# Patch embedding, attention, top-2 expert routing, shared expert and feed-forward

A Trainium2 kernel in raw Bass, and a series of changes to it. Each change is traced through the code, then its result is given.

Five engine programs (sp, act, gpsimd, vector, tensor) run side by side, and semaphores alone order their shared buffers. The first phase walks 16 groups of four token tiles: sp loads images into two alternating `xb` buffers, act and dve prepare them, and pe multiplies them by `wp` into `bank[0]`. Per-image attention goes through the block-diagonal `a_bd`, pool supplies the inverse standard deviations with a power of `neghalf`, and `gates` and `ranks` give each token its two experts and its row positions before pool scatters rows to `z_rows`. The second phase runs tiles of 256 rows through the expert weights chosen by `ejc`. The third gathers two expert rows per token, adds the shared expert, and applies the last feed-forward layers.

## The inputs

The reference program's inputs, by name, type and shape:

~~~text
x: float32 [128, 3, 224, 224]
L0_tok_W: float32 [128, 2352]
L0_tok_b: float32 [128]
L0_tok_class_token: float32 [1, 128]
L0_tok_pos_embed: float32 [65, 128]
L0_attn_W_c: float32 [256, 128]
L0_ffn_ln_in_g: float32 [128]
L0_ffn_ln_in_b: float32 [128]
L0_ffn_router_w: float32 [128, 16]
L0_ffn_router_b: float32 [16]
L0_ffn_ew1: float32 [16, 128, 512]
L0_ffn_eb1: float32 [16, 512]
L0_ffn_ew2: float32 [16, 512, 128]
L0_ffn_eb2: float32 [16, 128]
L0_ffn_sw1: float32 [128, 256]
L0_ffn_sb1: float32 [256]
L0_ffn_sw2: float32 [256, 128]
L0_ffn_sb2: float32 [128]
L0_ffn_ff_ln_g: float32 [128]
L0_ffn_ff_ln_b: float32 [128]
L0_ffn_ff_w1: float32 [128, 512]
L0_ffn_ff_b1: float32 [512]
L0_ffn_ff_w2: float32 [512, 128]
L0_ffn_ff_b2: float32 [128]
~~~

## The kernel

This version passes the check below. Parts that the changes do not touch are left out, as marked.

~~~python
from contextlib import ExitStack
import numpy as np
import concourse.bass as bass
from concourse import mybir
F32 = mybir.dt.float32
F32R = mybir.dt.float32r
BF16 = mybir.dt.bfloat16
U32 = mybir.dt.uint32
I32 = mybir.dt.int32
ALU = mybir.AluOpType
ACT = mybir.ActivationFunctionType
AX = mybir.AxisListType
P = 128
D = 128
BATCH, CH, IMG, PATCH = 128, 3, 224, 28
NP = IMG // PATCH
SEQ = NP * NP
KROWS = CH * PATCH
PATCH_TILES = BATCH * SEQ // P
TILES = PATCH_TILES + 1
GT = 4
GTOK = GT * P
GIMG = GTOK // SEQ
GROUPS = PATCH_TILES // GT
TOKENS = TILES * P
E, DH, DS = 16, 512, 256
EC, SC = DH // P, DS // P
TOPK = 2
TEMP = 0.7
SHARED = 0.25
EPS = 1e-5
EROWS = 256
EH = EROWS // P
CAP = -(-TOKENS // EROWS) * EROWS + EROWS
EXPERT_TILES = (TOKENS * TOPK + E * (EROWS - 1)) // EROWS
SPARE_TILES = EXPERT_TILES - TOKENS * TOPK // EROWS
ZROWS = E * CAP + SPARE_TILES * EROWS
MAIN = 21
BLOCKS = ((0, 32), (32, 64), (64, KROWS))
EXTRA = PATCH - MAIN
W_TILES = -(-MAIN // 4)
FOURTH = 96
DVE_GAPS = [(0, 0), (0, 2), (0, 4), (1, 4), (1, 6), (1, 0), (1, 2)]
POOL_GAPS = [(0, 1), (0, 3), (0, 5), (0, 6), (0, 7), (1, 3), (1, 5), (1, 7), (1, 1)]
assert MAIN == len(BLOCKS) * EXTRA and MAIN % 4 == 1
QUADS = MAIN // 4
UNITS = QUADS + 1
HALVES = 2
HTOK, HIMG = GTOK // HALVES, GIMG // HALVES
N_LOADS = 18
C_ID, C_MASK, C_CLS, C_KEEP, C_IOTA, C_PREF, C_BASE, C_TILE = 0, 128, 192, 193, 194, 210, 338, 354
C_END = C_TILE + 1
# ... lines 53 to 57 left out
V_LG, V_LB, V_FG, V_FB, V_TB = V_FB2 + 1, V_FB2 + 2, V_FB2 + 3, V_FB2 + 4, V_FB2 + 5
V_END = V_TB + 1
# ... lines 60 to 72 left out
def build(nc, consts, x, tok_w, tok_b, cls_tok, pos, w_c, ln_g, ln_b, r_w, r_b, ew1, eb1, ew2, eb2,
          sw1, sb1, sw2, sb2, f_g, f_b, fw1, fb1, fw2, fb2, out):
    with ExitStack() as ctx:
        def sb(name, shape, dt=F32):
            return ctx.enter_context(nc.sbuf_tensor(name, shape, dt))
        def sem(name):
            return ctx.enter_context(nc.semaphore(name))
        def dram(name, shape, dt=F32):
            return nc.dram_tensor(name, shape, dt, kind="Internal").ap()
# ... lines 82 to 90 left out
        ones = sb("ones", [P, P], BF16)
        neghalf = sb("neghalf", [P, 2 * GT])
        spare = sb("spare", [P, 1])
        cols = sb("cols", [P, V_END])
# ... lines 95 to 105 left out
        XCOLS = GIMG * NP * IMG
        XZ = XCOLS // 4
# ... lines 108 to 113 left out
        def carve(n):
            carved[0] += n
            assert carved[0] <= 2 * XCOLS
            return region[:, carved[0] - n:carved[0]]
        W = EC * P
# ... lines 119 to 149 left out
        def tm(name):
            return sb(name, [P, GT, D])
# ... lines 152 to 160 left out
        s_t = sb("s_t", [P, GT, SEQ])
        a_bd = tm("a_bd")
        h2 = tm("h2")
        z = [tm(f"z{u}") for u in range(2)]
# ... lines 165 to 199 left out
        one_e = sb("one_e", [P, E])
        cum = sb("cum", [P, E])
        cmp = sb("cmp", [P, E])
        ejt = sb("ejt", [P, 2])
        tj = sb("tj", [P, 1])
        ejc = sb("ejc", [1, EXPERT_TILES], I32)
        rowj = sb("rowj", [1, EXPERT_TILES], I32)
        tail = sb("tail", [1, E], I32)
        zeros = sb("zeros", [P, EH * D])
        zsrc = zeros[:, :].rearrange("p (h d) -> p h d", h=EH)
        bank = [ctx.enter_context(nc.psum_tensor(f"bank{i}", [P, 512], F32)) for i in range(8)]
        def tiles_of(b, w=D):
            return bank[b][:, 0:GT * w].rearrange("p (t d) -> p t d", t=GT)
        pa = bank[0]
        t1, t2, s_ps, t3 = tiles_of(2), bank[3], tiles_of(1), bank[5]
        c_ps, w_ps, t4, t5 = bank[2], bank[3], tiles_of(4), bank[5]
        l_ps = bank[6][:, 0:GT * E].rearrange("p (t e) -> p t e", t=GT)
        p_ps = bank[7][:, 0:(GT + 1) * E].rearrange("p (t e) -> p t e", t=GT + 1)
        w_laid, pads_zeroed = sem("w_laid"), sem("pads_zeroed")
        ld_id, ld_const, ld_w = sem("ld_id"), sem("ld_const"), sem("ld_w")
        memset_done, neghalf_set, dve_setup = sem("memset_done"), sem("neghalf_set"), sem("dve_setup")
        cls_var, cls_rstd, xcls_ready = sem("cls_var"), sem("cls_rstd"), sem("xcls_ready")
        setup_t, wp_t = sem("setup_t"), sem("wp_t")
        cols_ready, xclsT_ready = sem("cols_ready"), sem("xclsT_ready")
        xact_ready, block_moved, xunit_used = sem("xact_ready"), sem("block_moved"), sem("xunit_used")
        gap_zeroed_dve, gap_zeroed_pool = sem("gap_zeroed_dve"), sem("gap_zeroed_pool")
        wp_ready = sem("wp_ready")
        x_loaded = [[sem(f"x_loaded{k}{u}") for u in range(HALVES)] for k in range(2)]
        hF_ready, t1_done, h_ready = sem("hF_ready"), sem("t1_done"), sem("h_ready")
        var1_ready, rstd1_ready, xh_ready, vp_ready = sem("var1_ready"), sem("rstd1_ready"), sem("xh_ready"), sem("vp_ready")
        t2_done, xT_ready, s_done, smax_ready = sem("t2_done"), sem("xT_ready"), sem("s_done"), sem("smax_ready")
        e_ready, a_ready, t3_done, aT_ready = sem("e_ready"), sem("a_ready"), sem("t3_done"), sem("aT_ready")
        c_done, cT_ready, w_done, th_ready = sem("c_done"), sem("cT_ready"), sem("w_done"), sem("th_ready")
        t4_done, var2_ready, rstd2_ready, z_ready = sem("t4_done"), sem("var2_ready"), sem("rstd2_ready"), sem("z_ready")
        r_ready, t5_done, hT_ready, l_done = sem("r_ready"), sem("t5_done"), sem("hT_ready"), sem("l_done")
        rs_ready = sem("rs_ready")
        gate_ready, gexp_ready, m2_ready, p_done, pos_ready = (
            sem("gate_ready"), sem("gexp_ready"), sem("m2_ready"), sem("p_done"), sem("pos_ready"))
        dve_step = sem("dve_step")
        r_free, hT_free = sem("r_free"), sem("hT_free")
        z_free = [sem(f"z_free{u}") for u in range(2)]
# ... lines 241 to 264 left out
        A_STEPS, R_STEPS = 7, 16
        FF_BANK = (0, 5, 1, 2)
        DVE_STEPS, DVE_STEPS3 = A_STEPS + R_STEPS, 3
        def bc(ap, shape):
            return ap.to_broadcast(shape)
        def groups(eng, first, last, body):
            assert (last - first) % 2 == 0
            with eng.Fori(0, (last - first) // 2) as i:
                for j in range(first, first + 2):
                    body(i * 2 + j, j % 2, i + j // 2)
        def one(body, g):
            body(g, g % 2, g // 2)
        def plain(eng):
            eng.sem_inc(wait_carried, 1)
        def col(n):
            return cols[:, n:n + 1]
        def half(k, u):
            return xb[k].rearrange("p (u t x) -> p u t x", u=HALVES, x=PATCH)[:, u]
        def block_parts(k, u, n):
# ... lines 284 to 286 left out
            return buf[FOURTH:P, :, n * EXTRA:(n + 1) * EXTRA], buf[lo:hi, :, MAIN:PATCH]
        def zero_gap(eng, g, b, done):
            w = XCOLS // GIMG
            eng.memset(xb[g][2 * 32:FOURTH, b * w:(b + 1) * w], 0.0).then_inc(done, 1)
        def units_before(g, u):
            return g * (HALVES * UNITS) + u * UNITS
# ... lines 293 to 302 left out
        def _(sp):
            def load_x(g, k, u):
                for b in range(u * HIMG, (u + 1) * HIMG):
                    if isinstance(g, int) and g < 2:
                        for eng_zeroed, order in ((gap_zeroed_dve, DVE_GAPS), (gap_zeroed_pool, POOL_GAPS)):
                            if (g, b) in order:
                                sp.wait_ge(eng_zeroed, order.index((g, b)) + 1)
                    dst = xb[k][0:KROWS].rearrange("p (b n w) -> p b n w", b=GIMG, n=NP)[:, b]
                    for c in range(CH):
                        src = x[bass.ds(g * GIMG + b, 1), c].rearrange("o (n y) w -> y (o n) w", y=PATCH)
                        sp.dma_start(dst[c:KROWS:CH], src).then_inc(x_loaded[k][u], 16)
            def reload_x(g, k, u):
                sp.wait_ge(xact_ready, units_before(g - 2, u + 1))
                load_x(g, k, u)
            def stores(r, k, h, nt=GT):
                tile = r * GT - GT if nt == GT else PATCH_TILES
                sp.wait_ge(hT_ready, r + 1)
                sp.dma_start(ht_dram[:, bass.ds(tile, nt)],
                             hT[:, 0:nt * P].rearrange("p (t c) -> p t c", t=nt)).then_inc(hT_free, 16)
                sp.wait_ge(r_ready, r + 1)
                sp.dma_start(r_dram[:, bass.ds(tile, nt)], rr[:, 0:nt]).then_inc(r_free, 16)
            sp.dma_start(cst[:, :], consts).then_inc(ld_id, 16)
            sp.dma_start(wnat, tok_w.rearrange("h (c y x) -> h c y x", c=CH, y=PATCH)).then_inc(ld_w, 16)
            load_x(0, 0, 0)
            load_x(0, 0, 1)
            load_x(1, 1, 0)
            load_x(1, 1, 1)
            sp.wait_ge(memset_done, 1)
            for s in range(2, SPARE_TILES):
                at = E * CAP + s * EROWS
                sp.dma_start(z_rows[at:at + EROWS].rearrange("(h p) d -> p h d", p=P), zsrc).then_inc(spare_zeroed, 16)
            def step(g, k, h, nt=GT):
                reload_x(g + 2, k, 0)
                stores(g - 1, 1 - k, h - 1 + k, nt)
                reload_x(g + 2, k, 1)
            reload_x(2, 0, 0)
            reload_x(2, 0, 1)
            step(1, 1, 0, nt=1)
            for g in range(2, GROUPS - 2):
                one(step, g)
            one(stores, GROUPS - 3)
            one(stores, GROUPS - 2)
            one(stores, GROUPS - 1)
            one(stores, GROUPS)
            zero_tails(sp, 0)
            def expert_weights(j, n):
                ex = sp.value_load(ejc[0:1, bass.ds(j, 1)], min_val=0, max_val=E - 1)
                sp.wait_ge(w1l_ready, j - 3) if n >= 4 else None
                sp.dma_start(w1b[n % 4], ew1[bass.ds(ex, 1)].rearrange("o d h -> d (o h)")).then_inc(w1_loaded[n % 4], 16)
                sp.wait_ge(down_done, j - 3) if n >= 4 else None
                sp.dma_start(w2b[n % 4], ew2[bass.ds(ex, 1)].rearrange("o (c p) d -> p (o c) d", p=P))\
                  .then_inc(w2_loaded[n % 4], 16)
            def first_row(j):
                return sp.value_load(rowj[0:1, bass.ds(j, 1)], min_val=0, max_val=ZROWS - EROWS)
            def expert_rows(j, n, row=None):
                row = first_row(j) if row is None else row
                sp.wait_ge(tin_done, j - 3) if n >= 4 else None
                sp.dma_start(zin[n % 4], z_rows[bass.ds(row, EROWS)].rearrange("(h p) d -> p h d", p=P))\
                  .then_inc(zin_loaded[n % 4], 16)
            def expert_loads(j, n):
                expert_rows(j, n)
                expert_weights(j, n)
# ... lines 365 to 393 left out
            def load_ht(q, k, n, nt=GT):
                sp.wait_ge(u_done, n)
                sp.dma_start(ht3[k][:, 0:nt * P].rearrange("p (t c) -> p t c", t=nt),
                             ht_dram[:, bass.ds(q * GT, nt)]).then_inc(ht_loaded[k], 16)
# ... lines 398 to 407 left out
            def step3(q, k, h):
                store_out(q)
                load_ht(q + 5, (k + 5) % 2, q * 6 + 12)
            for q in range(2, 5):
                load_ht(q, q % 2, SC * (q - 1))
            groups(sp, 0, GROUPS - 6, step3)
            one(step3, GROUPS - 6)
            store_out(GROUPS - 5)
            load_ht(GROUPS, 0, (GROUPS - 5) * 6 + 12, 1)
# ... lines 417 to 421 left out
        def _(act):
            loads = [(vecs[V_EB1:V_EB2], eb1.rearrange("e (c p) -> (e c) p", p=P)),
# ... lines 424 to 431 left out
                     (rb[:, :], r_b.partition_broadcast(P))]
            assert len(loads) == N_LOADS
            for dst, src in loads:
                act.dma_start(dst, src).then_inc(ld_const, 16)
            act.wait_ge(ld_w, 16)
            act.wait_ge(pads_zeroed, 1)
            for c in range(1, CH):
                act.activation(wlaid[:, c:KROWS:CH], wnat[:, c, :, 0:MAIN], ACT.Copy).then_inc(w_laid, 1)
            for b in range(W_TILES):
                n = min(4, MAIN - 4 * b)
                act.wait_ge(wp_t, b + 1)
                act.activation(wp[:, 4 * b:4 * b + n].rearrange("p x h -> p (x h)"), bank[b][:, 0:n * P], ACT.Copy)\
                   .then_inc(wp_ready, 1)
# ... lines 445 to 450 left out
            def copy_units(g, k, lo, hi):
                for n in range(lo, hi):
                    u, i = divmod(n, UNITS)
                    for j in range(len(BLOCKS)):
                        if 4 * i <= j * EXTRA < 4 * i + 4:
                            act.wait_ge(block_moved, g * (HALVES * len(BLOCKS)) + (u * len(BLOCKS) + j + 1))
                    if n >= UNITS or not (isinstance(g, int) and g == 0):
                        act.wait_ge(xunit_used, units_before(g, u - 1) + (i + 1))
# ... lines 459 to 465 left out
            def take_patch(g):
                act.wait_ge(xunit_used, units_before(g, HALVES))
                act.activation(hF[:, :], pa[:, :], ACT.Identity, bias=col(V_TB)).then_inc(hF_ready, 1)
# ... lines 469 to 473 left out
            def take_z(g, k, h, nt=GT):
                if not (isinstance(g, int) and g == 0):
                    act.wait_ge(hT_free, g * 16)
                act.wait_ge(t5_done, g + 1)
                act.activation(hT[:, 0:nt * P], t5[:, 0:nt * P], ACT.Identity, scale=col(V_LG), bias=col(V_LB))\
                   .then_inc(hT_ready, 1)
            def take_r(g, k, h, nt=GT):
                if not (isinstance(g, int) and g == 0):
                    act.wait_ge(r_free, g * 16)
                act.wait_ge(rs_ready, g + 1)
                for t in range(nt):
                    ins = act.activation(rr[:, t], h2[:, t], ACT.Identity, scale=rs1[:, t:t + 1], bias=rs2[:, t:t + 1])
                ins.then_inc(r_ready, 1)
            def take_s(g):
                act.wait_ge(smax_ready, g + 1)
                act.activation(s_t[:, :, :], s_t[:, :, :], ACT.Exp).then_inc(e_ready, 1)
            def route_b(g, nt=GT):
                act.wait_ge(gate_ready, g + 1)
                act.activation(d18[:, 0:nt], d18[:, 0:nt], ACT.Exp, scale=1.0 / TEMP).then_inc(gexp_ready, 1)
            def take_a(g):
                act.wait_ge(t3_done, g + 1)
                act.activation(aT[:, :], t3[:, :], ACT.Copy).then_inc(aT_ready, 1)
            def take_c(g):
                act.wait_ge(c_done, g + 1)
                act.activation(cT[:, :], c_ps[:, :], ACT.Copy).then_inc(cT_ready, 1)
            def take_w(g, nt=GT):
                act.wait_ge(w_done, g + 1)
                act.activation(th[:, 0:nt * P], w_ps[:, 0:nt * P], ACT.Tanh, scale=0.5).then_inc(th_ready, 1)
            def body(g, k, h, ahead=2, nt=GT):
                def high(lo, hi):
                    if ahead:
                        copy_units(g + 1, 1 - k, lo, hi)
                def high_next(lo, hi):
                    if ahead > 1:
                        copy_units(g + 2, k, lo, hi)
                high(4, 5)
                take_x(g)
                high(5, 7)
                take_s(g)
                high(7, 9)
                take_a(g)
                high(9, 10)
                take_c(g)
                take_z(g, k, h, nt)
                high(10, 12)
                take_r(g, k, h, nt)
                route_b(g, nt)
                if ahead:
                    take_patch(g + 1)
                high_next(0, 1)
                take_w(g + 1)
                high_next(1, 4)
            take_w(0, 1)
            copy_units(0, 0, 0, HALVES * UNITS)
            copy_units(1, 1, 0, 1)
            take_patch(0)
            copy_units(1, 1, 1, 4)
            body(0, 0, 0, nt=1)
            groups(act, 1, GROUPS - 3, body)
            one(body, GROUPS - 3)
            body(GROUPS - 2, 0, GROUPS // 2 - 1, ahead=1)
            body(GROUPS - 1, 1, GROUPS // 2 - 1, ahead=0)
            one(take_z, GROUPS)
            one(take_r, GROUPS)
            route_b(GROUPS)
            zero_tails(act, E // 2)
            def take_in(j, n):
                act.wait_ge(h2l_ready, j - 1) if n > 1 else None
                act.wait_ge(tin_done, j + 1)
                act.activation(h2T[n % 2], bank[0][:, 0:EROWS], ACT.Identity, scale=col(V_LG), bias=col(V_LB))\
                   .then_inc(h2T_ready, 1)
            def silus(j, n, ahead=True):
                ex = act.value_load(ejc[0:1, bass.ds(j, 1)], min_val=0, max_val=E - 1)
                bias = [cols[:, bass.ds(ex * EC + c, 1)] for c in range(EC)]
                for c in range(EC):
                    if c == 2 and ahead:
                        take_in(j + 1, n + 1)
                    act.wait_ge(up_done, j * EC + c + 1)
                    act.activation(ehT[n % 2][:, c], bank[1 + c][:, 0:EROWS], ACT.Silu, bias=bias[c])\
                       .then_inc(eh_ready, 1)
            act.wait_ge(tab_ready, 1)
            act.wait_ge(memset_done, 1)
            act.wait_ge(neghalf_set, 1)
            act.activation(spare[:, :], neghalf[:, 0:1], ACT.Silu)
            take_in(0, 0)
            for j in range(4):
                silus(j, j)
            with act.Fori(1, EXPERT_TILES // 4 - 1) as i:
                act.activation(spare[:, :], neghalf[:, 0:1], ACT.Silu)
                for n in range(4):
                    silus(i * 4 + n, 4 + n)
            for j in range(EXPERT_TILES - 4, EXPERT_TILES):
                silus(j, j, ahead=j + 1 < EXPERT_TILES)
            def silu3(n, b, dst, bias, w):
                act.wait_ge(u_done, n + 1)
                act.activation(dst[:, 0:w], bank[b][:, 0:w], ACT.Silu, bias=bias).then_inc(u_used, 1)
            def sh_silu(q, n, nt=GT):
                for c in range(SC):
                    silu3(n + c, (4 + c) % 3, shs[:, c], col(V_SB1 + c), nt * P)
            def sh_out(q, nt=GT):
                act.wait_ge(shd_done, q + 1)
                act.activation(shF[:, 0:nt * P], bank[3][:, 0:nt * P], ACT.Identity, scale=SHARED, bias=sb2q[:, 0:1])\
                   .then_inc(shF_ready, 1)
# ... lines 577 to 581 left out
            def ff_silu(q, n, nt=GT):
                for c in range(EC):
                    silu3(n + c, FF_BANK[c], ffs[:, c], col(V_FB1 + c), nt * P)
            def ff_out(q, nt=GT):
                act.wait_ge(ffd_done, q + 1)
                act.activation(oF[:, 0:nt * P], bank[4][:, 0:nt * P], ACT.Identity, bias=col(V_FB2)).then_inc(oF_ready, 1)
            def ht_high(q, k, h, nt=GT):
                act.wait_ge(ht_loaded[k], h * 16 + 16)
                act.activation(hth[:, 0:nt * P], ht3[k][:, 0:nt * P], ACT.Copy).then_inc(hth_ready, 1)
# ... lines 591 to 597 left out
            def step3(q, k, h, sh3=GT, sh2=GT, z1=GT, now=GT, n=None):
                n = q * 6 + 6 if n is None else n
                if sh3:
                    ht_high(q + 3, 1 - k, h + (k + 3) // 2, sh3)
                ff_silu(q, n, now)
                if sh2:
                    sh_out(q + 2, sh2)
                if z1:
                    z_in(q + 1, z1)
                ff_out(q, now)
                if sh3:
                    sh_silu(q + 3, n + 4, sh3)
            groups(act, 0, GROUPS - 4, step3)
            one(step3, GROUPS - 4)
            step3(GROUPS - 3, 1, GROUPS // 2 - 2, sh3=1)
            last = (GROUPS - 3) * 6 + 12
            step3(GROUPS - 2, 0, GROUPS // 2 - 1, sh3=0, sh2=1, n=last)
            step3(GROUPS - 1, 1, GROUPS // 2 - 1, sh3=0, sh2=0, z1=1, n=last + EC)
            step3(GROUPS, 0, GROUPS // 2, sh3=0, sh2=0, z1=0, now=1, n=last + 2 * EC)
        @block.gpsimd
        def _(pool):
            pool.memset(neghalf[:, :], -0.5).then_inc(neghalf_set, 1)
            pool.wait_ge(neghalf_set, 1)
            for n in range(8):
                zero_gap(pool, *POOL_GAPS[n], gap_zeroed_pool)
            pool.wait_ge(wp_t, W_TILES)
            zero_gap(pool, *POOL_GAPS[8], gap_zeroed_pool)
            pool.wait_ge(gap_zeroed_pool, len(POOL_GAPS))
            def rstd(var_ready, n, dst, var, ready):
                pool.wait_ge(var_ready, n)
                pool.tensor_tensor(dst, var, neghalf[:, 0:var.shape[1]], ALU.pow).then_inc(ready, 1)
            pool.wait_ge(memset_done, 1)
            for u in range(2):
                at = E * CAP + u * EROWS
                pool.dma_start(z_rows[at:at + EROWS].rearrange("(h p) d -> p h d", p=P), zsrc).then_inc(z_free[u], 16)
            rstd(cls_var, 1, rstd1[:, 0:1], var1[:, 0:1], cls_rstd)
            def scatter(r, k, nt=GT):
                pool.wait_ge(z_ready, r + 1)
                pool.wait_ge(pos_ready, r + 1)
                plain(pool)
                for t in range(nt):
                    for s in range(TOPK):
                        n = t * TOPK + s
                        pool.indirect_dma_start(z_rows, bass.IndirectOffsetOnAxis(posg[k][:, n:n + 1], 0),
                                                z[k][:, t], None).then_inc(z_free[k], 16)
            def norms(g):
                rstd(var1_ready, g + 1, rstd1[:, :], var1[:, :], rstd1_ready)
                rstd(var2_ready, g + 1, rstd2[:, :], var2[:, :], rstd2_ready)
            def step(g, k, h):
                norms(g)
                scatter(g - 1, 1 - k)
            norms(0)
            norms(1)
            scatter(0, 0, 1)
            groups(pool, 2, GROUPS, step)
            rstd(var2_ready, GROUPS + 1, rstd2[:, :], var2[:, :], rstd2_ready)
            scatter(GROUPS - 1, 1)
            scatter(GROUPS, 0)
            pool.wait_ge(past_ready, 1)
            pool.tensor_tensor(past, past, bc(dsh[:, :].unsqueeze(1), [P, TILES * TOPK, E]), ALU.mult)\
                .then_inc(shift_ready, 1)
            def store_y(j, n):
                pool.wait_ge(yout_ready, j + 1)
                plain(pool)
                pool.dma_start(y_rows[bass.ds(j * EROWS, EROWS)].rearrange("(h p) d -> p h d", p=P), yout[n % 2])\
                    .then_inc(y_free[n % 2], 16)
            store_y(0, 0)
            store_y(1, 1)
            with pool.Fori(1, EXPERT_TILES // 2) as i:
                for n in range(2):
                    store_y(i * 2 + n, n)
            for k in range(2):
                pool.wait_ge(y_free[k], 16 * (EXPERT_TILES // 2))
            def gather(q, k, s, nt=GT, lo=0):
                if lo == 0:
                    if s == 0:
                        pool.wait_ge(idx_ready, q + 1)
                    if not (isinstance(q, int) and q < 2):
                        pool.wait_ge((mix0_done, mix_done)[s], q - 1)
                    plain(pool)
                for t in range(lo, nt):
                    n = t * TOPK + s
                    pool.indirect_dma_start(gat[k][:, t, s], None, y_rows,
                                            bass.IndirectOffsetOnAxis(gidx[k][:, n:n + 1], 0)).then_inc(gathered[s][k], 16)
            def norms3(q):
                rstd(var4_ready, q + 1, rstd1[:, :], var1[:, :], rstd4_ready)
            def step3(q, k, h, b=GT, a=GT):
                if b:
                    gather(q + 2, k, 1, min(b, GT // 2))
                norms3(q + 1)
                if b == GT:
                    gather(q + 2, k, 1, b, GT // 2)
                if a:
                    gather(q + 3, 1 - k, 0, a)
# ... lines 692 to 697 left out
            step3(0, 0, 0)
            groups(pool, 1, GROUPS - 3, step3)
            step3(GROUPS - 3, 1, GROUPS // 2 - 2, a=1)
            step3(GROUPS - 2, 0, GROUPS // 2 - 1, b=1, a=0)
            step3(GROUPS - 1, 1, GROUPS // 2 - 1, b=0, a=0)
        @block.vector
        def _(dve):
# ... lines 705 to 709 left out
            for n in range(3):
                zero_gap(dve, *DVE_GAPS[n], gap_zeroed_dve)
            dve.memset(wlaid, 0.0).then_inc(pads_zeroed, 1)
            dve.memset(ones[:, :], 1.0)
            dve.memset(a_bd[:, :, :], 0.0)
            dve.memset(zeros[:, :], 0.0)
            dve.memset(one_e[:, :], 1.0)
# ... lines 717 to 722 left out
            for j, (lo, hi) in enumerate(BLOCKS):
                for c in range(CH):
                    first = lo + (c - lo) % CH
                    rows = len(range(first, hi, CH))
                    y = (first - c) // CH
                    at = FOURTH + first - lo
                    dve.tensor_copy(wlaid[:, at:at + CH * (rows - 1) + 1:CH, j * EXTRA:(j + 1) * EXTRA],
                                    wnat[:, c, y:y + rows, MAIN:PATCH]).then_inc(w_laid, 1)
            zero_gap(dve, *DVE_GAPS[3], gap_zeroed_dve)
            zero_gap(dve, *DVE_GAPS[4], gap_zeroed_dve)
            dve.wait_ge(w_laid, CH + CH * len(BLOCKS))
            zero_gap(dve, *DVE_GAPS[5], gap_zeroed_dve)
            for j in range(len(BLOCKS)):
                move_block(0, 0, 0, 0, j)
            dve.wait_ge(wp_t, W_TILES)
            zero_gap(dve, *DVE_GAPS[6], gap_zeroed_dve)
            dve.wait_ge(ld_id, 16)
            dve.wait_ge(ld_const, 16 * N_LOADS)
            n = [0]
            def link(ins):
                n[0] += 1
                ins.then_inc(dve_setup, 1)
            def settle():
                dve.wait_ge(dve_setup, n[0])
            link(dve.tensor_copy(pref[:, :], cst[:, C_PREF:C_PREF + P]))
            link(dve.tensor_copy(base[:, :], cst[:, C_BASE:C_BASE + E]))
# ... lines 749 to 777 left out
            def attend_norm(g, k, link, settle):
                dve.wait_ge(h_ready, g + 1)
                stats(lambda t: h[k][:, t], GT, st, mv, link, settle)
                dve.tensor_scalar(var1[:, :], mv[:, :, 1], EPS, None, ALU.add).then_inc(var1_ready, 1)
            def body(r, k, h_, nt=GT, attn=True, ahead=2):
                m = [0]
                nk = nt * TOPK
# ... lines 785 to 789 left out
                def settle(n):
                    dve.wait_ge(dve_step, r * DVE_STEPS + n)
                def move(n):
                    if ahead:
                        move_block(r + 1, 1 - k, h_ + k, 1, n)
                def move_next(n):
                    if ahead > 1:
                        move_block(r + 2, k, h_ + 1, 0, n)
# ... lines 798 to 827 left out
                if attn:
# ... lines 829 to 836 left out
                    for i in range(2):
                        q = slice(i * SEQ, (i + 1) * SEQ)
                        ins = dve.tensor_tensor(a_bd[q, :, q], s_t[q], bc(rsm[q, :].unsqueeze(2), [SEQ, GT, SEQ]), ALU.mult)
                    ins.then_inc(a_ready, 1)
                dve.wait_ge(rstd2_ready, r + 1)
# ... lines 842 to 890 left out
            for g, u in ((0, 1), (1, 0)):
                for j in range(len(BLOCKS)):
                    move_block(g, g, 0, u, j)
            body(0, 0, 0, nt=1)
            groups(dve, 1, GROUPS - 3, body)
            one(body, GROUPS - 3)
            body(GROUPS - 2, 0, GROUPS // 2 - 1, ahead=1)
            body(GROUPS - 1, 1, GROUPS // 2 - 1, ahead=0)
# ... lines 899 to 902 left out
            def tlink(ins):
                n[0] += 1
                ins.then_inc(tab_step, 1)
                dve.wait_ge(tab_step, n[0])
# ... lines 907 to 965 left out
            dve.wait_ge(w3_loaded, 64)
            for w, high, low in ((fw1_t, fw1h, fw1l), (sw1_t, sw1h, sw1l)):
                tlink(dve.tensor_copy(high, w))
                dve.tensor_tensor(low, w, high, ALU.subtract).then_inc(fw_parts, 1)
            with dve.Fori(1, EXPERT_TILES // 4 - 1) as i:
                for n in range(4):
# ... lines 972 to 974 left out
            def copy_idx(q, k, nt=GT):
                dve.tensor_copy(gidx[k][:, 0:nt * TOPK], pos_all[:, bass.ds(q * (GT * TOPK), nt * TOPK)]).then_inc(idx_ready, 1)
# ... lines 977 to 989 left out
            def step_of(q, at):
                dve.wait_ge(dve_step3, q * DVE_STEPS3 + at)
            def mix1(q, k, h_, nt=GT):
                dve.wait_ge(gathered[1][k], h_ * (16 * GT) + 16 * nt)
                dve.wait_ge(mix0_done, q + 1)
                add_rows(q, k, 1, nt, mix_done)
# ... lines 996 to 1010 left out
            def h4_low(q, nt=GT):
                dve.wait_ge(h4T_ready, q + 1)
                dve.tensor_tensor(h4l[:, 0:nt * P], h4T[:, 0:nt * P], h4h[:, 0:nt * P], ALU.subtract).then_inc(h4l_ready, 1)
# ... lines 1014 to 1023 left out
            def ht_low(q, k, nt=GT):
                dve.wait_ge(hth_ready, q + 1)
                dve.tensor_tensor(htl[:, 0:nt * P], ht3[k][:, 0:nt * P], hth[:, 0:nt * P], ALU.subtract).then_inc(htl_ready, 1)
            def step3(q, k, h_, out=GT, m1=GT, m2=GT, m3=GT, sh3=GT):
                if m1:
                    norm(q + 1, m1)
                if out:
                    out3(q - 1, out)
                if m3:
                    copy_idx(q + 3, 1 - k, m3)
                if m1:
                    z_out(q + 1, m1)
                if sh3:
                    ht_low(q + 3, 1 - k, sh3)
                if m2:
                    mix0(q + 2, k, h_ + 1, m2)
                    mix1(q + 2, k, h_ + 1, m2)
                if m1:
                    h4_low(q + 1, m1)
                if m2:
                    mix_stats(q + 2, m2)
# ... lines 1045 to 1051 left out
            ht_low(2, 0)
            mix1(0, 0, 0)
            mix_stats(0)
            norm(0)
            z_out(0)
            copy_idx(2, 0)
            h4_low(0)
            mix0(1, 1, 0)
            mix1(1, 1, 0)
            mix_stats(1)
            step3(0, 0, 0, out=0)
            groups(dve, 1, GROUPS - 3, step3)
            step3(GROUPS - 3, 1, GROUPS // 2 - 2, m3=1, sh3=1)
            step3(GROUPS - 2, 0, GROUPS // 2 - 1, m2=1, m3=0, sh3=0)
            step3(GROUPS - 1, 1, GROUPS // 2 - 1, m1=1, m2=0, m3=0, sh3=0)
            step3(GROUPS, 0, GROUPS // 2, m1=0, m2=0, m3=0, sh3=0)
            out3(GROUPS, 1)
        @block.tensor
        def _(pe):
            pe.wait_ge(ld_id, 16)
            pe.wait_ge(memset_done, 1)
            pe.wait_ge(w_laid, CH + CH * len(BLOCKS))
            for s in range(MAIN):
                ins = pe.transpose(bank[s // 4][:, (s % 4) * P:(s % 4 + 1) * P], wlaid[:, :, s], ident)
                if s % 4 == 3 or s == MAIN - 1:
                    ins.then_inc(wp_t, 1)
            def patch(g, lo, hi):
                for n in range(lo, hi):
                    u, i = divmod(n, UNITS)
                    pe.wait_ge(xact_ready, units_before(g, u) + (i + 1))
                    out_cols = pa[:, u * HTOK:(u + 1) * HTOK]
                    for s in range(4 * i, min(4 * i + 4, MAIN)):
                        cols_in = xquad[i][:, s % 4 // 2, :, s % 2] if i < QUADS else xlast[:, :]
                        ins = pe.matmul(out_cols, wp[:, s], cols_in, start=s == 0, stop=s == MAIN - 1)
                    ins.then_inc(xunit_used, 1)
            def transposes(dst, src, nt, done):
                for t in range(nt):
                    ins = pe.transpose(dst(t), src(t), ident)
                ins.then_inc(done, 1)
            def scores(g):
                pe.wait_ge(xT_ready, g + 1)
                for t in range(GT):
                    ins = pe.matmul(s_ps[:, t], xT[:, t * P:(t + 1) * P],
                                    xs[:, 2 * t:2 * t + 2].rearrange("p i s -> p (i s)"), start=True, stop=True)
                ins.then_inc(s_done, 1)
            def context(g):
                pe.wait_ge(vp_ready, g + 1)
                pe.wait_ge(aT_ready, g + 1)
                for t in range(GT):
                    ins = pe.matmul(c_ps[:, t * P:(t + 1) * P], vp[:, t], aT[:, t * P:(t + 1) * P], start=True, stop=True)
                ins.then_inc(c_done, 1)
            def t_th(g, nt=GT):
                pe.wait_ge(th_ready, g + 1)
                transposes(lambda t: t4[:, t], lambda t: th[:, t * P:(t + 1) * P], nt, t4_done)
            def t_zz(g, k, nt=GT):
                pe.wait_ge(z_ready, g + 1)
                transposes(lambda t: t5[:, t * P:(t + 1) * P], lambda t: z[k][:, t], nt, t5_done)
            def gates(g, k, nt=GT):
                pe.wait_ge(hT_ready, g + 1)
                for t in range(nt):
                    ins = pe.matmul(l_ps[:, t], hT[:, t * P:(t + 1) * P], rw[:, :], start=True, stop=True)
                ins.then_inc(l_done, 1)
            def ranks(g, nt=GT):
                pe.wait_ge(m2_ready, g + 1)
                pe.matmul(p_ps[:, 0:nt], pref[:, :], m2[:, 0:nt], start=True, stop=False)
                ins = pe.matmul(p_ps[:, nt], ones[:, :], m2[:, nt - 1], start=False, stop=nt == 1)
                for s in range(nt - 1):
                    if s == 0:
                        pe.matmul(p_ps[:, 1:nt], ones[:, :], m2[:, 0:nt - 1], start=False, stop=False)
                    else:
                        pe.matmul(p_ps[:, 1 + s:nt + 1], ones[:, :], m2[:, 0:nt - s], start=False, stop=False)
                if nt > 1:
                    ins = pe.matmul(p_ps[:, nt], ones[:, :], m2[:, 0], start=False, stop=True)
                ins.then_inc(p_done, 1)
            def body(g, k, h, ahead=True, nt=GT):
                def patches(lo, hi):
                    if ahead:
                        patch(g + 1, lo, hi)
                pe.wait_ge(hF_ready, g + 1)
                transposes(lambda t: t1[:, t], lambda t: hF[:, t * P:(t + 1) * P], GT, t1_done)
                patches(0, 1)
                t_th(g, nt)
                patches(1, 3)
                pe.wait_ge(xh_ready, g + 1)
                transposes(lambda t: t2[:, t * P:(t + 1) * P], lambda t: xh[:, t], GT, t2_done)
                patches(3, 4)
                scores(g)
                patches(4, 8)
                pe.wait_ge(a_ready, g + 1)
                transposes(lambda t: t3[:, t * P:(t + 1) * P], lambda t: a_bd[:, t], GT, t3_done)
                patches(8, 9)
                context(g)
                t_zz(g, k, nt)
                patches(9, 10)
                gates(g, k, nt)
                patches(10, 12)
                pe.matmul(w_ps[:, :], wc[:, 1], xT[:, :], start=True, stop=False)
                ranks(g, nt)
                pe.wait_ge(cT_ready, g + 1)
                pe.matmul(w_ps[:, :], wc[:, 0], cT[:, :], start=False, stop=True).then_inc(w_done, 1)
            pe.wait_ge(ld_const, 16 * N_LOADS)
            pe.transpose(bank[7][:, 0:V_END], vecs, ident[0:V_END, 0:V_END]).then_inc(setup_t, 1)
            pe.wait_ge(cols_ready, 1)
            pe.wait_ge(xcls_ready, 1)
            pe.transpose(bank[7][:, P:2 * P], xcls, ident).then_inc(setup_t, 1)
            pe.wait_ge(xclsT_ready, 1)
            pe.wait_ge(wp_ready, W_TILES)
            pe.matmul(w_ps[:, 0:P], wc[:, 1], xclsT, start=True, stop=True).then_inc(w_done, 1)
            patch(0, 0, HALVES * UNITS)
            body(0, 0, 0, nt=1)
            groups(pe, 1, GROUPS - 1, body)
            body(GROUPS - 1, 1, GROUPS // 2 - 1, ahead=False)
            t_th(GROUPS)
            t_zz(GROUPS, 0)
            gates(GROUPS, 0)
            ranks(GROUPS)
            pe.wait_ge(ejt_ready, 1)
            for c in range(2):
                ins = pe.transpose(bank[6][0:1, c * P:(c + 1) * P], ejt[:, c:c + 1], ident)
            ins.then_inc(tej_done, 1)
            def t_in(j, n, h):
                pe.wait_ge(zin_loaded[n % 4], h * 16 + 16)
                if n > 0:
                    pe.wait_ge(h2T_ready, j)
                for i in range(EH):
                    ins = pe.transpose(bank[0][:, i * P:(i + 1) * P], zin[n % 4][:, i], ident)
                ins.then_inc(tin_done, 1)
            def up(j, n, h):
                pe.wait_ge(h2l_ready, j + 1)
                pe.wait_ge(w1l_ready, j + 1)
                terms = ((w1h, h2h), (w1h, h2l), (w1l, h2h))
                for c in range(EC):
                    if n > 0:
                        pe.wait_ge(eh_ready, j * EC + (c + 1 - EC))
                    for i, (w, v) in enumerate(terms):
                        ins = pe.matmul(bank[1 + c][:, 0:EROWS], w[n % 2][:, c * P:(c + 1) * P], v[n % 2],
                                        start=i == 0, stop=i == len(terms) - 1)
                    ins.then_inc(up_done, 1)
            def down(j, n, h):
# ... lines 1191 to 1214 left out
            def in_parts(dst, c, terms, nt):
                for i, (w, v) in enumerate(terms):
                    ins = pe.matmul(dst, w[:, c * P:(c + 1) * P], v[:, 0:nt * P], start=i == 0, stop=i == len(terms) - 1)
                ins.then_inc(u_done, 1)
            def sh_up(q, n, nt=GT):
# ... lines 1220 to 1229 left out
            def t_sh(q, nt=GT):
                pe.wait_ge(shF_ready, q + 1)
                transposes(lambda t: bank[6][:, t * P:(t + 1) * P], lambda t: shF[:, t * P:(t + 1) * P], nt, tsh_done)
            def t_z(q, nt=GT):
                pe.wait_ge(z4_ready, q + 1)
                transposes(lambda t: bank[5][:, t * P:(t + 1) * P], lambda t: z4[:, t], nt, tz_done)
# ... lines 1236 to 1251 left out
            def t_out3(q, nt=GT):
                pe.wait_ge(oF_ready, q + 1)
                pe.wait_ge(out_ready, q + 1)
                transposes(lambda t: bank[7][:, t * P:(t + 1) * P], lambda t: oF[:, t * P:(t + 1) * P], nt, tout3_done)
# ... lines 1256 to 1267 left out
            def step3(q, k, h, sh3=GT, sh2=GT, z1=GT, now=GT, n=None):
                n = q * 6 + 6 if n is None else n
                ff_up(q, n, now)
                if sh2:
                    sh_down(q + 2, n, sh2)
                ff_down(q, n, now, sh2, z1)
                if sh3:
                    sh_up(q + 3, n + 4, sh3)
                t_out3(q, now)
            groups(pe, 0, GROUPS - 4, step3)
            one(step3, GROUPS - 4)
            step3(GROUPS - 3, 1, (GROUPS - 3) // 2, sh3=1)
            last = (GROUPS - 3) * 6 + 12
# ... lines 1281 to 1283 left out
_INS = ["x", "L0_tok_W", "L0_tok_b", "L0_tok_class_token", "L0_tok_pos_embed", "L0_attn_W_c", "L0_ffn_ln_in_g",
# ... lines 1285 to 1287 left out
def kernel(**inputs):
# ... lines 1289 to 1296 left out
    for name, a in arrays.items():
        args.append(nc.dram_tensor(name, a.shape, _mybir.dt.from_np(a.dtype), kind="ExternalInput").ap())
    out = nc.dram_tensor("out_0", (BATCH, SEQ + 1, D), _mybir.dt.float32, kind="ExternalOutput").ap()
# ... lines 1300 to 1303 left out
~~~

## The check

Each version is built for the chip and then run in the instruction-level simulator with its race detector on. The run must end, and the outputs must be finite and agree with the reference within bounds. A version can fail by a data race (a PSUM bank conflict among them), a semaphore race, a deadlock, NaN or inf, wrong values, a read of memory that it has not written, or a refusal by the build. The simulator fills memory that was never written with NaN and refuses most reads of bytes that still belong to an earlier tile.

## Change 1, to the kernel above

~~~diff
--- before.py
+++ after.py
@@ -217,7 +217,7 @@
         p_ps = bank[7][:, 0:(GT + 1) * E].rearrange("p (t e) -> p t e", t=GT + 1)
         w_laid, pads_zeroed = sem("w_laid"), sem("pads_zeroed")
         ld_id, ld_const, ld_w = sem("ld_id"), sem("ld_const"), sem("ld_w")
-        memset_done, neghalf_set, dve_setup = sem("memset_done"), sem("neghalf_set"), sem("dve_setup")
+        memset_done, dve_setup = sem("memset_done"), sem("dve_setup")
         cls_var, cls_rstd, xcls_ready = sem("cls_var"), sem("cls_rstd"), sem("xcls_ready")
         setup_t, wp_t = sem("setup_t"), sem("wp_t")
         cols_ready, xclsT_ready = sem("cols_ready"), sem("xclsT_ready")
@@ -327,7 +327,7 @@
             load_x(0, 0, 1)
             load_x(1, 1, 0)
             load_x(1, 1, 1)
-            sp.wait_ge(memset_done, 1)
+            sp.wait_ge(memset_done, 2)
             for s in range(2, SPARE_TILES):
                 at = E * CAP + s * EROWS
                 sp.dma_start(z_rows[at:at + EROWS].rearrange("(h p) d -> p h d", p=P), zsrc).then_inc(spare_zeroed, 16)
@@ -338,8 +338,7 @@
             reload_x(2, 0, 0)
             reload_x(2, 0, 1)
             step(1, 1, 0, nt=1)
-            for g in range(2, GROUPS - 2):
-                one(step, g)
+            groups(sp, 2, GROUPS - 2, step)
             one(stores, GROUPS - 3)
             one(stores, GROUPS - 2)
             one(stores, GROUPS - 1)
@@ -514,8 +513,8 @@
                 take_a(g)
                 high(9, 10)
                 take_c(g)
+                high(10, 12)
                 take_z(g, k, h, nt)
-                high(10, 12)
                 take_r(g, k, h, nt)
                 route_b(g, nt)
                 if ahead:
@@ -552,8 +551,7 @@
                     act.activation(ehT[n % 2][:, c], bank[1 + c][:, 0:EROWS], ACT.Silu, bias=bias[c])\
                        .then_inc(eh_ready, 1)
             act.wait_ge(tab_ready, 1)
-            act.wait_ge(memset_done, 1)
-            act.wait_ge(neghalf_set, 1)
+            act.wait_ge(memset_done, 2)
             act.activation(spare[:, :], neghalf[:, 0:1], ACT.Silu)
             take_in(0, 0)
             for j in range(4):
@@ -616,8 +614,8 @@
             step3(GROUPS, 0, GROUPS // 2, sh3=0, sh2=0, z1=0, now=1, n=last + 2 * EC)
         @block.gpsimd
         def _(pool):
-            pool.memset(neghalf[:, :], -0.5).then_inc(neghalf_set, 1)
-            pool.wait_ge(neghalf_set, 1)
+            pool.memset(neghalf[:, :], -0.5).then_inc(memset_done, 1)
+            pool.wait_ge(memset_done, 1)
             for n in range(8):
                 zero_gap(pool, *POOL_GAPS[n], gap_zeroed_pool)
             pool.wait_ge(wp_t, W_TILES)
@@ -626,7 +624,7 @@
             def rstd(var_ready, n, dst, var, ready):
                 pool.wait_ge(var_ready, n)
                 pool.tensor_tensor(dst, var, neghalf[:, 0:var.shape[1]], ALU.pow).then_inc(ready, 1)
-            pool.wait_ge(memset_done, 1)
+            pool.wait_ge(memset_done, 2)
             for u in range(2):
                 at = E * CAP + u * EROWS
                 pool.dma_start(z_rows[at:at + EROWS].rearrange("(h p) d -> p h d", p=P), zsrc).then_inc(z_free[u], 16)
@@ -1069,7 +1067,7 @@
         @block.tensor
         def _(pe):
             pe.wait_ge(ld_id, 16)
-            pe.wait_ge(memset_done, 1)
+            pe.wait_ge(memset_done, 2)
             pe.wait_ge(w_laid, CH + CH * len(BLOCKS))
             for s in range(MAIN):
                 ins = pe.transpose(bank[s // 4][:, (s % 4) * P:(s % 4 + 1) * P], wlaid[:, :, s], ident)
@@ -1145,8 +1143,8 @@
                 patches(9, 10)
                 gates(g, k, nt)
                 patches(10, 12)
+                ranks(g, nt)
                 pe.matmul(w_ps[:, :], wc[:, 1], xT[:, :], start=True, stop=False)
-                ranks(g, nt)
                 pe.wait_ge(cT_ready, g + 1)
                 pe.matmul(w_ps[:, :], wc[:, 0], cT[:, :], start=False, stop=True).then_inc(w_done, 1)
             pe.wait_ge(ld_const, 16 * N_LOADS)
~~~

The change drops neghalf_set, has pool's neghalf memset increment memset_done with its printed later waits raised to 2, rolls sp's loop into groups, and moves high(10, 12) ahead of take_z and ranks ahead of the first w_ps matmul. Two things are to be checked: whether each reader's memset_done wait covers the memset it needs, and whether copy_units' waits can be met while pe awaits hT_ready.

In the kernel before the edit, `sp.wait_ge(memset_done, 1)` puts `dve.memset(zeros[:, :], 0.0)` ahead of the DMAs that read `zsrc`, so dve raises memset_done. Now `pool.memset(neghalf[:, :], -0.5).then_inc(memset_done, 1)` raises it too. The raised waits on sp, act, pe and pool need both increments. Pool's first wait, `pool.wait_ge(memset_done, 1)`, needs one of two. dve's printed start, three `zero_gap` calls and its memsets, waits for nothing from pool, so its increment may land on either side of this wait, which cannot tell whose memset has ended.

In `copy_units`, units 10 and 11 give u = 1 and i = 4, 5. No block start 0, 7 or 14 falls there, and the xunit_used waits are (g + 1) * 12 + 5 and + 6. pe issues ten units of g + 1 before `gates` waits, so these are met.

No read of neghalf rests on pool's first wait: neghalf is read behind the wait for 2. The check still counts pool's wait for 1 as a semaphore race.

Verdict: it fails with a semaphore race.

Result: the version failed with a semaphore race.

~~~text
SemaphoreRace: DVE (I-3158) increments semaphore 105:memset_done from 1 to 2 and is not ordered after Pool (I-2725)'s wait for it >= 1, which can be met by Pool (I-2723) (incremented it to 1) and also by this update: on hardware the wait may pass after either.
~~~

## Change 2, to the kernel above

~~~diff
--- before.py
+++ after.py
@@ -338,8 +338,7 @@
             reload_x(2, 0, 0)
             reload_x(2, 0, 1)
             step(1, 1, 0, nt=1)
-            for g in range(2, GROUPS - 2):
-                one(step, g)
+            groups(sp, 2, GROUPS - 2, step)
             one(stores, GROUPS - 3)
             one(stores, GROUPS - 2)
             one(stores, GROUPS - 1)
@@ -514,8 +513,8 @@
                 take_a(g)
                 high(9, 10)
                 take_c(g)
+                high(10, 12)
                 take_z(g, k, h, nt)
-                high(10, 12)
                 take_r(g, k, h, nt)
                 route_b(g, nt)
                 if ahead:
@@ -616,8 +615,8 @@
             step3(GROUPS, 0, GROUPS // 2, sh3=0, sh2=0, z1=0, now=1, n=last + 2 * EC)
         @block.gpsimd
         def _(pool):
-            pool.memset(neghalf[:, :], -0.5).then_inc(neghalf_set, 1)
-            pool.wait_ge(neghalf_set, 1)
+            pool.memset(neghalf[:, :], -0.5).then_inc(memset_done, 1)
+            pool.wait_ge(memset_done, 1)
             for n in range(8):
                 zero_gap(pool, *POOL_GAPS[n], gap_zeroed_pool)
             pool.wait_ge(wp_t, W_TILES)
@@ -1145,8 +1144,8 @@
                 patches(9, 10)
                 gates(g, k, nt)
                 patches(10, 12)
+                ranks(g, nt)
                 pe.matmul(w_ps[:, :], wc[:, 1], xT[:, :], start=True, stop=False)
-                ranks(g, nt)
                 pe.wait_ge(cT_ready, g + 1)
                 pe.matmul(w_ps[:, :], wc[:, 0], cT[:, :], start=False, stop=True).then_inc(w_done, 1)
             pe.wait_ge(ld_const, 16 * N_LOADS)
~~~

The change points pool's neghalf memset and the wait after it at memset_done, rolls sp's loop into groups, and moves high(10, 12) ahead of take_z and ranks ahead of the first w_ps matmul. Two things are to be checked: whether memset_done at 1 implies that zeros is written before sp's DMAs read it, and whether act's wait on neghalf_set has an increment that meets it.

`pool.memset(neghalf[:, :], -0.5)` is pool's first instruction and now raises memset_done, while `zeros` is written by dve. In the kernel before the edit, sp's wait for 1 stood for dve's memsets, so dve raises memset_done as well. The semaphore has two sources, and 1 no longer implies that `zeros` is written, since pool's increment alone gives it.

The same doubt falls on `pool.wait_ge(memset_done, 1)`, right behind the memset. It is meant for neghalf, but dve's increment also satisfies it. dve's printed start, `zero_gap` calls and memsets, waits for nothing from pool, so nothing printed places its increment after pool's wait. That is a semaphore race at pool's second instruction.

On act, `act.wait_ge(neghalf_set, 1)` loses the increment that the neghalf memset carried: none printed remains against a wait for 1, so act would park before `take_in(0, 0)`. That second fault lies behind 16 trips of act's `body`, whereas pool's ambiguous wait comes at the start, so the race is met first.

Verdict: it fails with a semaphore race.

Result: the version failed with a semaphore race.

~~~text
SemaphoreRace: DVE (I-3159) increments semaphore 105:memset_done from 1 to 2 and is not ordered after Pool (I-2726)'s wait for it >= 1, which can be met by Pool (I-2724) (incremented it to 1) and also by this update: on hardware the wait may pass after either.
~~~

## Change 3, to the kernel above

~~~diff
--- before.py
+++ after.py
@@ -338,8 +338,7 @@
             reload_x(2, 0, 0)
             reload_x(2, 0, 1)
             step(1, 1, 0, nt=1)
-            for g in range(2, GROUPS - 2):
-                one(step, g)
+            groups(sp, 2, GROUPS - 2, step)
             one(stores, GROUPS - 3)
             one(stores, GROUPS - 2)
             one(stores, GROUPS - 1)
@@ -514,8 +513,8 @@
                 take_a(g)
                 high(9, 10)
                 take_c(g)
+                high(10, 12)
                 take_z(g, k, h, nt)
-                high(10, 12)
                 take_r(g, k, h, nt)
                 route_b(g, nt)
                 if ahead:
@@ -1075,6 +1074,7 @@
                 ins = pe.transpose(bank[s // 4][:, (s % 4) * P:(s % 4 + 1) * P], wlaid[:, :, s], ident)
                 if s % 4 == 3 or s == MAIN - 1:
                     ins.then_inc(wp_t, 1)
+            WARM = 3
             def patch(g, lo, hi):
                 for n in range(lo, hi):
                     u, i = divmod(n, UNITS)
@@ -1157,6 +1157,8 @@
             pe.wait_ge(xclsT_ready, 1)
             pe.wait_ge(wp_ready, W_TILES)
             pe.matmul(w_ps[:, 0:P], wc[:, 1], xclsT, start=True, stop=True).then_inc(w_done, 1)
+            for _ in range(WARM):
+                pe.matmul(bank[1][:, :], a_bd[:, 0], a_bd[:, :].rearrange("p t d -> p (t d)"), start=True, stop=True)
             patch(0, 0, HALVES * UNITS)
             body(0, 0, 0, nt=1)
             groups(pe, 1, GROUPS - 1, body)
~~~

The change adds three matmuls of a_bd into bank[1] before the first patch, rolls sp's loop into groups, and moves high(10, 12) ahead of take_z. Two things are to be checked: whether a_bd is fully written and left unmodified while those matmuls read it, and whether every earlier reader of bank[1] has finished before they write it.

`dve.memset(a_bd[:, :, :], 0.0)` writes all 128 by 512 values. `dve.memset(zeros[:, :], 0.0)`, which memset_done vouches for to sp, follows it on the same strict FIFO queue, and pe has passed memset_done at 1 before the new matmuls. The next writer, the `tensor_tensor` into `a_bd[q, :, q]`, multiplies `s_t`, which `take_s` exponentiates from the result of `scores(0)`. pe issues those scores behind the three matmuls, and matmuls complete in program order (the Trainium skill, "TensorE: Matmul & The Clock Gate"). `a_bd` holds still.

`bank[1]` took transposes 4 to 7, read by act's copy b = 1 into `wp`. `pe.wait_ge(wp_ready, W_TILES)` asks for 6, one per copy, so that read has ended. Later, `scores` overwrites all 512 columns with `start=True`.

sp's loop makes 6 trips of two, groups 2 to 13, with the same k. `high(10, 12)` needs six units of g + 1, and pe issues ten before `gates`.

Verdict: it passes the check.

Result: the version passed the check.
